# A change to a kernel

A Trainium2 kernel in raw Bass. Each change is traced through the code before it is run; then its result is given, and at the end why.

## The inputs

From the reference program:

~~~python
kernel_name = 'mk_seq_postln_d1_jaxref_r4_6ea376'
~~~

The reference program's inputs, by name, type and shape:

~~~text
L0_attn_x: float32 [1, 4096, 256]
L0_attn_Wqkv_w: float32 [256, 256]
L0_attn_Wqkv_b: float32 [256]
L0_attn_U: float32 [16, 32]
L0_attn_Wo_w: float32 [256, 256]
L0_ffn_w1_w: float32 [1024, 256]
L0_ffn_w1_s: float32 [1024]
L0_ffn_w2_w: float32 [1024, 256]
L0_ffn_w2_s: float32 [1024]
L0_ffn_h1_w: float32 [1024, 1024]
L0_ffn_h1_s: float32 [1024]
L0_ffn_h2_w: float32 [1024, 1024]
L0_ffn_h2_s: float32 [1024]
L0_ffn_w3_w: float32 [256, 1024]
L0_ffn_w3_s: float32 [256]
~~~

## The kernel

This version passes the check below. Parts that the changes do not touch are left out, as marked.

~~~python
import itertools
from contextlib import ExitStack
import numpy as np
import concourse.bass as bass
from concourse import mybir
F32, F32R, BF16, I32 = mybir.dt.float32, mybir.dt.float32r, mybir.dt.bfloat16, mybir.dt.int32
ALU = mybir.AluOpType
ACT = mybir.ActivationFunctionType
AX = mybir.AxisListType
P = 128
N, D, H = 4096, 256, 16
DK = D // H
HALF = DK // 2
NT = N // P
QW = 512
NQ = N // QW
TQ = QW // P
HT = NT // H
KT = N // P
DC = D // P
# ... lines 21 to 25 left out
KQ = 8
KEYS = KQ * P
QPB = KT // KQ
PAIRS = 2 * KT
NB_ALL = NQ * NBLK
SLOTS = 3
RING = 6
ROUND = 1.5 * 2.0 ** 23
EPS = 1e-5
YS = 2
XB, FB = 3, 4
WCHUNKS = (2 * DC * HID + 2 * HC * HID + HC * D) // QW
# ... lines 38 to 63 stand in the diff
           25: ((22, 1), (24, 0), (30, 3))}
LATE_BLOCKS = range(8, NB_ALL - 1)
LATE = [KT * _b + _u for _b in LATE_BLOCKS for _u in LATE_AT]
LATE_NUMBER = {_u: _k for _k, _u in enumerate(LATE)}
PLACES = {}
for _b in LATE_BLOCKS:
    for _u, _at in LATE_AT.items():
        for _what, (_v, _place) in zip((0, 1, "sums"), _at):
            PLACES.setdefault((KT * _b + _v, _place), []).append((_what, KT * _b + _u))
ACT_PAIRS = [(_u, _s) for _u in range(NB_ALL * KT) for _s in range(1 if _u in LATE_NUMBER else 2)]
# ... lines 74 to 86 left out
class Steps:
    def __init__(self, eng, sem, base=0):
        self.eng, self.sem, self.base, self.n = eng, sem, base, 0
    def did(self, ins):
        ins.then_inc(self.sem, 1)
        self.n += 1
    def settle(self):
        self.eng.wait_ge(self.sem, self.base + self.n)
def postln_block(nc, a, out):
    ctx = ExitStack()
    with ctx:
        def sb(name, shape, dt):
            return ctx.enter_context(nc.sbuf_tensor(name, shape, dt))
        def sem(name):
            return ctx.enter_context(nc.semaphore(name))
        KSD = nc.dram_tensor("KSD", (H, 2 * DK + 1, N), F32).ap()
        QSD = nc.dram_tensor("QSD", (H, 2 * DK + 2, N), F32).ap()
        ident = sb("ident", [P, P], F32)
        identb = sb("identb", [P, P], BF16)
        sgn = sb("sgn", [P, 2, DC, D], BF16)
        alpha = sb("alpha", [P, 2, D], F32)
# ... lines 108 to 112 left out
        sm = sb("sm", [P, 8, H], F32)
# ... lines 114 to 116 left out
        yq = sb("yq", [P, TQ, D], F32)
        same = sb("same", [P, QW], F32)
        flag = sb("flag", [1, 2], I32)
        epsc = sb("epsc", [P, 1], F32)
# ... lines 121 to 140 left out
        with ExitStack() as life:
# ... lines 142 to 145 left out
            PB, KSL, QSL, V17, accS, Y, LS, rl, first_y, first_x = scope(
                ("PB", [P, RING, 2 * QW], F32),
                ("KSL", [P, 2, 2, KEYS], F32R),
                ("QSL", [P, 2, 2, QW], F32R),
                ("V17", [P, NT, H, DK + 1], F32),
                ("accS", [P, QW], F32),
                ("Y", [P, YS, H, DK], F32),
                ("LS", [P, NB_ALL, H], F32),
                ("rl", [P, H], F32),
                ("first_y", [P, TQ * D], F32),
                ("first_x", [P, TQ, D], F32))
            mlp[True] = mlp_memory(True, weights)
            first_x1T = mlp[True][9]
            first_qb = first_y[:, 0:TQ * D // 2].bitcast(BF16).rearrange("p (i d) -> p i d", d=D)
# ... lines 160 to 166 stand in the diff
            ("rq", [P, TQ, H, DK], F32), ("rk", [P, TQ, H, DK], F32), ("rkT", [P, 2, QW], F32),
            ("sqq", [P, 2, QW], F32R), ("sqk", [P, 2, QW], F32R),
# ... lines 169 to 188 stand in the diff
        setup_full, setup_read = sem("setup_full"), sem("setup_read")
        q_high, k_high, q_abs, k_abs = sem("q_high"), sem("k_high"), sem("q_abs"), sem("k_abs")
        consts_ready, dve_s = sem("consts_ready"), sem("dve_s")
        q_first, consts_first = sem("q_first"), [sem(f"consts_first{k}") for k in range(2)]
        k_first = [sem(f"k_first{k}") for k in range(2)]
        q_out, k_out = [sem(f"q_out{g}") for g in range(NQ)], [sem(f"k_out{g}") for g in range(NQ)]
# ... lines 195 to 210 left out
        def wait_alone(eng, *waits):
            waits = [(sem, value if isinstance(value, int) else eng.to_reg(value)) for sem, value in waits]
            eng.wait_ge(consts_in, 16)
            for sem, value in waits:
                eng.wait_ge(sem, value)
        first, again = attempt("first", 3 * DK + 1), attempt("again", 3 * DK + 2)
# ... lines 217 to 288 left out
        def attend_act(act, at, n0, blocks, one):
            for pair in range(2 * blocks * KT):
                act.wait_ge(at["scores_ready"], n0 * PAIRS + (pair + 1 + one))
                if pair >= RING or one:
                    act.wait_ge(at["probs_free"], n0 * KT + (max(0, (pair - RING) // 2 + 1) + one))
# ... lines 294 to 296 left out
        def attend_dve(v, at, n0, blocks, one):
            sums = accS[:, :].rearrange("p (b f) -> p b f", f=VW)
            for b in range(blocks):
                s = Steps(v, at["dve_step"], n0 * 2 + (2 * b + 2 * one))
                v.wait_ge(at["probs_free"], n0 * KT + (b * KT + KT + one))
                if b > 0 or one:
                    v.wait_ge(at["y_ready"], n0 + (b + one))
                v.transpose(accS[:, :], ACC).then_inc(at["acc_saved"], 1)
# ... lines 305 to 310 left out
                v.tensor_tensor(Y[:, b % YS, :, :], sums[:, :, 0:DK], rl[:, :].unsqueeze(2).to_broadcast([P, H, DK]),
                                ALU.mult).then_inc(at["y_ready"], 1)
        y_rows = a["y"].rearrange("(n r) (q c) -> n (r q) c", n=NB_ALL, c=H * DK)
        def load_keys(sp, at, q, hb, rows=(0, 1)):
            k = q % QPB
            ks = KSD.rearrange("(s e) r k -> e r s k", e=2)
            for e in rows:
                for r0, r1, to in ((0, 2 * DK, 0), (DK, 2 * DK, 2 * DK)):
                    sp.dma_start(KSL[64 * e + to:64 * e + to + r1 - r0, q % 2, :, :].bitcast(F32),
                                 ks[e, r0:r1, 2 * hb:2 * hb + 2, k * KEYS:(k + 1) * KEYS]).then_inc(at["k_in"][q % 2], 16)
        def load_consts(sp, q, hb, came):
            ks = KSD.rearrange("(s e) r k -> e r s k", e=2)
            for e in range(2):
                sp.dma_start(KSL[64 * e + 3 * DK:64 * e + 3 * DK + 1, q % 2, :, :].bitcast(F32),
                             ks[e, 2 * DK:2 * DK + 1, 2 * hb:2 * hb + 2, 0:KEYS]).then_inc(came, 16)
        def load_queries(sp, at, b, hb, j, came=None):
            qs = QSD.rearrange("(s e) r k -> e r s k", e=2)
            for e in range(2):
                for r0, r1, to in ((0, DK, 0), (0, at["rows"] - DK, DK)):
                    sp.dma_start(QSL[64 * e + to:64 * e + to + r1 - r0, b % 2, :, :].bitcast(F32),
                                 qs[e, r0:r1, 2 * hb:2 * hb + 2, bass.ds(j * QW, QW)]).then_inc(came or at["q_in"][b % 2], 16)
        def attend_sp(sp, at, n0, j0, blocks, one):
# ... lines 333 to 344 left out
            for q in range(blocks * QPB):
                if q >= 2:
                    sp_wait(at["scores_ready"], n0 * PAIRS + ((q - 1) * 2 * KQ + one))
                load_keys(sp, at, q, q // QPB % NBLK)
                b = q // QPB
                if q % QPB == 1:
                    if b > 0:
                        spill(b - 1)
                    if b + 1 < blocks:
                        load_queries(sp, at, b + 1, (b + 1) % NBLK, j0 + (b + 1) // NBLK)
# ... lines 355 to 367 stand in the diff
                for k in range(TQ):
                    for c in range(DC):
                        ins = pe.transpose(turned[:, k * DC + c, :], qb[:, k, c * P:(c + 1) * P], identb[:, :])
            elif what == PR:
                pe.wait_ge(qT_saved, g + 1)
                for k in range(2):
                    for c in range(DC):
                        ins = pe.matmul(bank[:, k * D:(k + 1) * D], qTb[:, (2 * i + k) * DC + c, :], sgn[:, 0, c, :],
                                        start=c == 0, stop=c == DC - 1)
            elif what in (KT_, QT_):
                src, ready = (rk, rk_ready) if what == KT_ else (rq, rq_ready)
                pe.wait_ge(ready, 2 * g + 2)
                for k in range(TQ):
                    ins = pe.transpose(bank[:, k * P:(k + 1) * P], src[:, k, 8 * i:8 * i + 8, :].rearrange("p a f -> p (a f)"),
# ... lines 382 to 388 stand in the diff
                for half in range(2):
                    ins = pe.matmul(bank[0:H, :], nbk[:, half, :], src[:, half, :], start=half == 0, stop=half == 1)
            elif what == KM:
# ... lines 392 to 397 stand in the diff
                    eng.wait_ge(k_first[k], 64)
# ... lines 399 to 405 stand in the diff
            use = USE[what, i, g]
            bank = PS[:, bank_number[use], :]
            if what in (XT, KT_, KG, QT_):
                act.wait_ge(setup_full, use + 1)
                if what == XT:
                    if g:
                        act.wait_ge(setup_full, USE[PR, 1, g - 1] + 1)
                    act.copy(qTb[:, :, :].rearrange("p a b -> p (a b)"), bank.bitcast(BF16)).then_inc(qT_saved, 1)
                elif what == KT_:
                    if g:
# ... lines 416 to 430 stand in the diff
                    act.wait_ge(setup_full, USE[QN, 0, g - 1] + 1)
                act.activation(sqq[:, :, :], qhl[:, 0, :, :].bitcast(F32), ACT.Abs).then_inc(q_abs, 1)
        def quantise(v, s, g):
            m = mx[:, g % 2, :, :]
            src = xg[:, g % 2, :, :]
            v.wait_ge(x_in[g % 2], 16 * (g // 2) + 16)
            s.did(v.tensor_reduce(m[:, 0, :], src, AX.X, ALU.max, apply_absolute_value=True))
            s.settle()
            maxima(v, s, m)
            for i in range(TQ):
                ins = v.tensor_scalar(xq[:, i, :], src[:, i, :], m[:, 1, i:i + 1], 7.0, ALU.mult, ALU.mult)
            ins.then_inc(x_used, 1)
            v.wait_ge(x_used, g + 1)
            if g:
                v.wait_ge(setup_full, USE[XT, 0, g - 1] + 1)
            v.tensor_scalar(qb[:, :, :], xq[:, :, :], ROUND, -ROUND, ALU.add, ALU.add).then_inc(q_ready, 1)
            v.wait_ge(q_ready, g + 1)
        def rotate_queries(v, s, g):
# ... lines 449 to 457 left out
            if g:
                v.wait_ge(setup_full, USE[QT_, 1, g - 1] + 1)
            v.tensor_tensor(rq[:, :, :, 0:HALF], t[0], t[1], ALU.subtract).then_inc(rq_ready, 1)
            v.tensor_tensor(rq[:, :, :, HALF:DK], t[2], t[3], ALU.add).then_inc(rq_ready, 1)
        def keys_of(x):
            return x.rearrange("p i c f -> p (i c) f").rearrange("p (h k) f -> p h k f", h=TQ // HT)
        def rotate_keys(v, s, g):
# ... lines 465 to 472 left out
            for k, (x, y) in enumerate(((even, cos), (odd, sin), (even, sin), (odd, cos))):
                s.did(v.tensor_tensor(t[k], x, y, ALU.mult))
            s.settle()
            if g:
                v.wait_ge(setup_full, USE[KT_, 1, g - 1] + 1)
            v.tensor_tensor(rkv[:, :, :, 0:HALF], t[0], t[1], ALU.subtract).then_inc(rk_ready, 1)
            v.tensor_tensor(rkv[:, :, :, HALF:DK], t[2], t[3], ALU.add).then_inc(rk_ready, 1)
        def setup_dve(v, s, what, i, g):
            use = USE[what, i, g]
            bank = PS[:, bank_number[use], :]
            before = use < len(BEFORE)
# ... lines 484 to 489 stand in the diff
                    if g:
# ... lines 491 to 496 stand in the diff
                v.wait_ge(setup_full, use + 1)
                for k in range(2):
                    ins = v.scalar_tensor_tensor(xq[:, 2 * i + k, :], bank[:, k * D:(k + 1) * D],
                                                 m[:, 2, 2 * i + k:2 * i + k + 1], alpha[:, 0, :], ALU.mult, ALU.mult)
                ins.then_inc(setup_read, 1)
                if i == 1:
                    v.wait_ge(setup_read, use + 1)
                    v.tensor_tensor(V17[:, g * TQ:(g + 1) * TQ, :, 0:DK], xq[:, :, :].rearrange("p i (c f) -> p i c f", f=DK),
                                    bias[:, :].rearrange("p (c f) -> p c f", f=DK).unsqueeze(1).to_broadcast([P, TQ, H, DK]),
                                    ALU.add).then_inc(proj_saved, 1)
                    v.wait_ge(proj_saved, g + 1)
# ... lines 508 to 535 stand in the diff
                    v.wait_ge(q_out[g - 1], 80)
                v.tensor_copy(sqr[:, :], bank[0:H, :]).then_inc(setup_read, 1)
            elif what == KN:
                v.wait_ge(setup_full, use + 1)
                v.tensor_reduce(kmp[:, 2 * g:2 * g + 2], bank[0:H, :].rearrange("p (u k) -> p u k", u=2), AX.X,
                                ALU.max).then_inc(setup_read, 1)
            elif what == KM:
                v.wait_ge(setup_full, use + 1)
                v.tensor_reduce(kmp[:, H:H + 1], bank[0:H, 0:H], AX.X, ALU.max).then_inc(setup_read, 1)
                v.wait_ge(setup_read, use + 1)
# ... lines 546 to 554 stand in the diff
                    rotate_queries(v, s, n)
        def store_keys(eng, g, p, halves=(0, 1)):
# ... lines 557 to 585 stand in the diff
                             sqr[:, :].bitcast(F32)).then_inc(q_out[g], 16)
            if what == KM:
                b = g // 2
                if b == 0:
                    return
                sp.wait_ge(consts_ready, b + 1)
                store_consts(sp, b)
        def store_consts(eng, b):
            eng.dma_start(KSD[BL * b:BL * b + BL, 2 * DK:2 * DK + 1, 0:KEYS].rearrange("h a k -> (h a) k"),
                          kcr[BL * b:BL * b + BL, :].bitcast(F32)).then_inc(consts_out[b], 16)
        x_rows = a["x"].rearrange("(t p) d -> p t d", p=P)
        def load_x(sp, g):
            sp.dma_start(xg[:, g % 2, :, :], x_rows[:, g * TQ:(g + 1) * TQ, :]).then_inc(x_in[g % 2], 16)
# ... lines 599 to 615 left out
        def late_scores_pe(pe, at, unit, e):
# ... lines 617 to 620 left out
            if n == 0 and e == 0:
                pe.wait_ge(setup_read, len(USE))
# ... lines 623 to 643 left out
        def first_pe(pe, at):
# ... lines 645 to 650 left out
            pe.wait_ge(setup_read, len(BEFORE))
# ... lines 652 to 656 left out
            for unit in range(NB_ALL * KT):
# ... lines 658 to 671 left out
                if n == FIRST_W:
                    pe.wait_ge(fx1T_split, 2)
                    pe.wait_ge(least_weight, 1)
                    pe.transpose(MISC[0:1, 0:P], sm[:, 5, 1:2], ident[:, :]).then_inc(weights_T, 1)
                place(unit, 2)
                if unit % KT == 0:
                    pe.wait_ge(at["acc_saved"], unit // KT + 1)
# ... lines 679 to 698 left out
        def exponentials_dve(v, s, unit):
            k = LATE_NUMBER[unit]
            for e in range(2):
                v.wait_ge(poly_scores, 2 * k + e + 1)
                v.tensor_scalar(ey[:, e * QW:(e + 1) * QW], MISC, LOG2E, -126.0, ALU.mult, ALU.max).then_inc(poly_read, 1)
# ... lines 704 to 718 left out
            v.scalar_tensor_tensor(late_dve[k % 2], ey, POW2[0], et, ALU.add, ALU.mult).then_inc(poly_ready, 1)
            v.wait_ge(poly_ready, k + 1)
        def check_dve(v, s, n):
# ... lines 722 to 729 left out
            v.nop().then_inc(weights_checked, 1)
            if n + 1 in itertools.accumulate(WPIECES) and ready is not w_in[True][2]:
                v.nop().then_inc(ready, 1)
        def first_dve(v, s, at):
            e, c, f = Steps(v, dve_e), Steps(v, dve_w), Steps(v, dve_f)
            for unit in range(NB_ALL * KT):
# ... lines 736 to 755 left out
                if n == FIRST_W:
# ... lines 757 to 759 left out
                    v.tensor_scalar(flag[:, 1:2], sm[0:1, 6, 1:2], -1.0, 1.0, ALU.mult, ALU.add).then_inc(exact_ready, 1)
# ... lines 761 to 1028 left out
        def feed_sp(sp, exact):
# ... lines 1030 to 1035 left out
            def load_x(g):
                k = g % XB * TQ
                for s in range(4):
                    sp.dma_start(xb[s * VW:(s + 1) * VW, k:k + TQ, :], x_v[g, s]).then_inc(x_back, 16)
# ... lines 1040 to 1060 left out
        def feed_pe(pe, exact):
# ... lines 1062 to 1098 left out
            def layer23(g, l, between):
                for o in range(HC):
                    if o >= 4:
                        pe.wait_ge(read[l], g * HC + o - 3)
                    bank = o + 5 if l == 2 else 7 + o // 2
# ... lines 1104 to 1140 left out
            if exact:
                for done in (yT_ready, o_ready, x1T_ready):
                    pe.nop().then_inc(done, 1)
# ... lines 1144 to 1152 left out
        def feed_act(act, exact):
            _, _, _, SL, hf, _, _, _, hidden, x1p = mlp[exact]
            x1_whole = SL[:, :, :] if exact else x1p[:, 0, :, :]
            def sqrt(call, slots):
                act.wait_ge(var_ready, call)
                act.activation(rs[:, 0, slots[0]:slots[-1] + 1, :], mv[:, slots[0]:slots[-1] + 1, :, 1], ACT.Sqrt,
                               bias=epsc[:, :]).then_inc(std_ready, 1)
            def part_o(g):
                act.wait_ge(yT_ready, g + 1)
                act.copy(qTb[:, :, :], MISCB[:, 0:8, :]).then_inc(yT_saved, 1)
# ... lines 1163 to 1186 left out
            if exact:
                for done in (yT_saved, std_ready, x1T_saved):
                    act.nop().then_inc(done, 1)
# ... lines 1190 to 1198 left out
        def feed_dve(v, exact):
            xb, yb, qb2, SL, hf, _, _, _, hidden, x1p = mlp[exact]
            def split(sf, whole, parts, ready):
                sf.did(v.tensor_copy(parts[0], whole))
                sf.settle()
                v.tensor_tensor(parts[1], whole, parts[0], ALU.subtract).then_inc(ready, 1)
# ... lines 1205 to 1211 left out
            def part_y(sf, g):
# ... lines 1213 to 1221 left out
                v.tensor_scalar(qb2[:, :, :], yq[:, :, :], ROUND, -ROUND, ALU.add, ALU.add).then_inc(y_ready, 1)
# ... lines 1223 to 1257 left out
            def gate(sf, g):
                for o in range(HC):
                    v.wait_ge(silu_saved, g * HC + o + 1)
                    v.scalar_tensor_tensor(hf[:, o % FB, :] if exact else hidden[0][:, 0, o, :], PS[:, 2 * (o % 2) + 1, :], s12[:, 1, o:o + 1],
                                           SL[:, o % 2, :], ALU.mult, ALU.mult).then_inc((l_read if exact else l_saved)[0], 1)
# ... lines 1263 to 1265 left out
            def residual(sf, g):
                xg = xb[:, bass.ds(g % XB * TQ, TQ), :]
                v.wait_ge(l_ready[3], g + 1)
                v.tensor_tensor(yq[:, :, :], out_bank, s3[:, :].unsqueeze(1).to_broadcast([P, TQ, D]),
                                ALU.mult).then_inc(l_saved[3], 1)
# ... lines 1271 to 1291 left out
            if exact:
                for done in (y_ready, var_ready, x1_ready, x1_split):
                    v.nop().then_inc(done, 1)
# ... lines 1295 to 1301 left out
            with v.Fori(1, NQ - 1) as g:
                k = body(g, True, False, (g - 1) * K + n)
                assert k == K, k
            n += (NQ - 2) * K
            n += body(NQ - 1, False, False, n)
            norms(Steps(v, dve_f, n), NQ + 2, None, NQ - 1)
        def first_keys(eng, e):
# ... lines 1309 to 1328 stand in the diff
                    sp.wait_ge(first["y_out"][k], 16 * (NB_ALL // 2))
                sp.wait_ge(attended, 1)
                feed_sp(sp, exact)
            def again_sp(sp):
                for k in range(2):
                    sp.wait_ge(first["y_out"][k], 16 * (NB_ALL // 2))
                maxima_sp(sp)
                sp.wait_ge(again["dve_step"], 2)
                with sp.Fori(0, NQ) as j:
                    attend_sp(sp, again, j * NBLK, j, NBLK, 1)
                for k in range(2):
                    sp.wait_ge(again["y_out"][k], 16 * (NB_ALL // 2) + 1)
                first_chunk_sp(sp)
            then_mlp(sp, mlp_sp, again_sp)
# ... lines 1343 to 1348 stand in the diff
            for q in range(2):
                for h in range(BL):
                    s, e = divmod(h, 2)
                    pool.dma_start(KSL[64 * e + 3 * DK:64 * e + 3 * DK + 1, q, s, :].bitcast(F32),
                                   kcr[h:h + 1, :].bitcast(F32)).then_inc(consts_first[q], 16)
            store_consts(pool, 0)
            pool.wait_ge(setup_read, len(USE))
            pool.wait_ge(q_out[NQ - 1], 80)
            pool.wait_ge(k_out[NQ - 1], 128)
            pool.wait_ge(consts_out[NBLK - 1], 16)
            for n in range(WCHUNKS):
                pool.wait_ge(first["probs_free"], IN_RING[CHECK_UNITS[n]] - PIECES + 1)
                if n >= PIECES:
                    pool.wait_ge(weights_checked, n - PIECES + 1)
                pool.dma_start(weight_piece(True, n)[0], a["mlp"][:, n * QW:(n + 1) * QW]).then_inc(wc_in[n % PIECES], 16)
            pool.wait_ge(late_free, len(LATE))
            unit = KT * (NB_ALL - 1)
            for n in range(WCHUNKS):
                piece, ready = weight_piece(True, n)
                if ready is w_in[True][2]:
                    unit += 1
                    pool.wait_ge(first["probs_free"], IN_RING[unit])
                    pool.dma_start(piece, a["mlp"][:, n * QW:(n + 1) * QW]).then_inc(ready, 16)
            def mlp_pool(pool, exact):
                pool.wait_ge(attended, 1)
                feed_pool(pool, exact)
            then_mlp(pool, mlp_pool, lambda pool: None)
# ... lines 1376 to 1400 stand in the diff
            def again_pe(pe):
                maxima_pe(pe)
                pe.nop().then_inc(again["scores_ready"], 1)
                pe.nop().then_inc(again["probs_free"], 1)
                with pe.Fori(0, NQ) as j:
                    attend_pe(pe, again, j * NBLK, NBLK, 1)
                first_chunk_again_pe(pe)
            pe.wait_ge(sums_checked, 1)
            pe.transpose(MISC[0:1, 0:P], sm[:, 5, 0:1], ident[:, :]).then_inc(sums_T, 1)
            then_mlp(pe, feed_pe, again_pe)
        @block.scalar
        def _(act):
            for dst, src in ((ident[:, :], a["ident"]), (gblk[:, :], a["mask"]), (UTt[:, :], a["UT"])):
                act.dma_start(dst, src).then_inc(consts_in, 16)
            for dst, src in ((bias[:, :], a["bias"]), (rotk[:, :, :], a["rotk"]), (rotq[:, :, :, :], a["rotq"]),
                             (s3[:, :], a["s3"]), (s12[:, :, :], a["s12"])):
# ... lines 1417 to 1426 stand in the diff
                with act.Fori(0, NQ) as j:
                    attend_act(act, again, j * NBLK, NBLK, 1)
            then_mlp(act, feed_act, again_act)
        @block.vector
        def _(v):
            s = Steps(v, dve_p)
# ... lines 1433 to 1476 stand in the diff
            first_dve(v, s, first)
            v.wait_ge(sums_T, 1)
            v.tensor_reduce(sm[0:1, 6, 0:1], MISC[0:1, 0:P], AX.X, ALU.min).then_inc(sums_checked, 1)
            v.wait_ge(sums_checked, 2)
            v.tensor_scalar(flag[:, 0:1], sm[0:1, 6, 0:1], -1.0, 1.0, ALU.mult, ALU.add).then_inc(flag_ready, 1)
            def mlp_dve(v, exact):
                v.nop().then_inc(attended, 1)
                feed_dve(v, exact)
            def again_dve(v):
# ... lines 1486 to 1489 left out
                v.memset(ACC, 0.0).then_inc(again["acc_saved"], 2)
                v.nop().then_inc(again["y_ready"], 1)
                for k in range(YS):
                    v.nop().then_inc(again["y_out"][k], 1)
# ... lines 1494 to 1497 left out
def kernel(**inputs):
# ... lines 1499 to 1507 left out
    rq = rot_tables(p[:, None] + P * np.arange(NT)[None, :])
    rk = rot_tables(H * (p[:, None, None] + P * np.arange(HT)[None, :, None]) + np.arange(H)[None, None, :])
    def rows(w, n):
# ... lines 1511 to 1538 left out
~~~

## The check

Each version is built for the chip and then run in the instruction-level simulator with its race detector on. The run must end, and the outputs must be finite and agree with the reference within bounds. A version can fail by a data race, a semaphore race, a deadlock, NaN or inf, wrong values, a read of memory that it has not written, or a refusal by the build. The simulator fills memory that was never written with NaN and refuses most reads of bytes that still belong to an earlier tile. The race detector takes semaphore waits and drains, with what follows from them, as order. Queue order serves between TensorE's matmuls and transposes, except in the row-tile case below; on another engine it does not order a compute instruction's write after an earlier compute instruction's read, whatever the distance. It also counts as data races, when nothing orders them, two engines on one PSUM bank and 32-partition quadrant, reads included; two matmuls from different row tiles of one tiling mode into one bank and quadrant; and two Pool instructions in which different Q7 cores both read or both write the same 16 partitions, the cores being counted from each operand's start partition. A wait on an engine's compute instruction covers its earlier compute instructions. Most reads of SBUF or PSUM bytes last written under another tensor's name are refused, padding included.

## Change 1, to the kernel above

~~~diff
--- before.py
+++ after.py
@@ -38,26 +38,26 @@
 SUM_LOW, SUM_HIGH = 1e-26, 1e37
 SHIFT = 0.04
 WPIECES = [2 * DC * HID // QW, HC * HID // QW, HC * HID // QW, HC * D // QW]
-XT, PR, KT_, KG, KN, KM, QT_, QN = "XT", "PR", "KT", "KG", "KN", "KM", "QT", "QN"
-BEFORE = [(XT, 0, 0), (PR, 0, 0), (PR, 1, 0), (KT_, 0, 0), (KT_, 1, 0), (XT, 0, 1), (KG, 0, 0), (KG, 1, 0),
-          (QT_, 0, 0), (QT_, 1, 0), (PR, 0, 1), (PR, 1, 1), (KN, 0, 0), (QN, 0, 0), (KT_, 0, 1), (KT_, 1, 1),
-          (KG, 0, 1), (KG, 1, 1), (KN, 0, 1), (KM, 0, 1), (XT, 0, 2), (PR, 0, 2), (PR, 1, 2)]
+XT, PR, KT_, KG, KN, KM, QT_, QN, WS, WT = "XT", "PR", "KT", "KG", "KN", "KM", "QT", "QN", "WS", "WT"
+BEFORE = [(XT, 0, 0), (PR, 0, 0), (PR, 1, 0), (XT, 0, 1), (PR, 0, 1), (PR, 1, 1), (KT_, 0, 0), (KT_, 1, 0), (KG, 0, 0),
+          (KG, 1, 0), (KN, 0, 0), (QT_, 0, 0), (QT_, 1, 0), (QN, 0, 0), (KT_, 0, 1), (KT_, 1, 1), (KG, 0, 1), (KG, 1, 1),
+          (KN, 0, 1), (KM, 0, 1)]
 VISITS = ((XT, 0, 2), (PR, 0, 4), (PR, 1, 6), (QT_, 0, 12), (QT_, 1, 14), (QN, 0, 17), (KT_, 0, 19), (KT_, 1, 21),
           (KG, 0, 24), (KG, 1, 26), (KN, 0, 29), (KM, 0, 33))
-SETUP_AT = {3: (QT_, 0, 1), 5: (QT_, 1, 1), 8: (QN, 0, 1)}
+SETUP_AT = {3: (QT_, 0, 1), 5: (QT_, 1, 1), 8: (QN, 0, 1), 11: (WS, 0, 0), 16: (WT, 0, 0)}
 for _g in range(2, NQ):
     for _what, _i, _u in VISITS:
         if (_what, _i, _g) not in BEFORE and (_what != KM or _g % 2):
             assert _u + KT * (_g - 2) not in SETUP_AT
             SETUP_AT[_u + KT * (_g - 2)] = (_what, _i, _g)
-AFTER = {(PR, 1, 0): [("keys", 0), ("quantise", 1), ("queries", 0)], (PR, 1, 1): [("keys", 1)],
-         (QN, 0, 0): [("quantise", 2)], (PR, 1, 2): [("queries", 1)], (QT_, 1, 1): [("queries", 2)]}
+AFTER = {(PR, 1, 0): [("keys", 0)], (PR, 1, 1): [("queries", 0)], (KT_, 1, 0): [("keys", 1)],
+         (KM, 0, 1): [("quantise", 2), ("queries", 1)]}
 for _g in range(2, NQ):
     AFTER[QT_, 1, _g] = [("keys", _g)]
-    if _g > 2:
-        AFTER[PR, 1, _g] = [("queries", _g)]
+    AFTER[PR, 1, _g] = [("queries", _g)]
     if _g < NQ - 1:
         AFTER[KG, 1, _g] = [("quantise", _g + 1)]
+AFTER[QN, 0, 1] = [("means", 0)]
 USE = {_v: _k for _k, _v in enumerate(BEFORE + [SETUP_AT[_u] for _u in sorted(SETUP_AT)])}
 assert len(USE) == len(BEFORE) + len(SETUP_AT)
 LATE_AT = {1: ((0, 1), (2, 1), (11, 3)), 11: ((5, 1), (9, 1), (19, 1)), 14: ((12, 3), (17, 1), (26, 0)),
@@ -160,7 +160,7 @@
             MK, MQ, mrow = scope(("MK", [P, N], F32R), ("MQ", [P, N], F32R), ("mrow", [P, 2, P], F32R))
         with ExitStack() as life:
             mlp[False] = mlp_memory(False, weight_tiles(life, False))
-        (TD, TP, xg, xq, qb, rq, rk, rkT, sqq, sqk, qhl, khl, sqr, kcr, rotq, rotk, bias, UTt, gblk, ones, nbk,
+        (TD, TP, xg, xq, qb, rq, rk, rkT, sqq, sqk, qhl, khl, sqr, kcr, rotq, rotk, bias, UTt, gblk, gblk_1, ones, nbk,
          kmp) = scope(
             ("TD", [P, 4 * QW], F32), ("TP", [P, 4 * QW], F32),
             ("xg", [P, 2, TQ, D], F32), ("xq", [P, TQ, D], F32), ("qb", [P, TQ, D], BF16),
@@ -169,20 +169,26 @@
             ("qhl", [P, 2, 2, QW], F32R), ("khl", [P, 2, 2, QW], F32R),
             ("sqr", [H, QW], F32R), ("kcr", [H, KEYS], F32R),
             ("rotq", [P, 2, NT, HALF], F32), ("rotk", [P, 2, HT * H * HALF], F32), ("bias", [P, D], F32),
-            ("UTt", [2 * DK, P], F32), ("gblk", [P, P], F32), ("ones", [P, KEYS], F32),
+            ("UTt", [2 * DK, P], F32), ("gblk", [P, P], F32), ("gblk_1", [P, P], F32), ("ones", [P, KEYS], F32),
             ("nbk", [P, 2, H], F32R), ("kmp", [H, 4 * H], F32))
         PS = ctx.enter_context(nc.psum_tensor("PS", [P, 8, QW], F32))
         ACC, MISC = PS[:, 6, :], PS[:, 7, :]
         MISCB = MISC.bitcast(BF16).rearrange("p (a b) -> p a b", b=P)
         SGNB = PS[:, 4, :].bitcast(BF16).rearrange("p (a b) -> p a b", b=P)
-        W = TD[:, 0:1024].rearrange("p (w c d) -> p w c d", w=2, d=D)
-        WA = TD[:, 1024:2048].rearrange("p (w c d) -> p w c d", w=2, d=D)
-        WB = TP[:, 0:1024].rearrange("p (w c d) -> p w c d", w=2, d=D)
-        WSG = TP[:, 1024:1536].bitcast(BF16).rearrange("p (w c d) -> p w c d", w=2, d=D)
+        flat = yq[:, :, :].rearrange("p i d -> p (i d)")
+        W = [w.rearrange("p (c d) -> p c d", d=D) for w in (TD[:, 0:512], flat[:, 0:512])]
+        WA = [w.rearrange("p (c d) -> p c d", d=D) for w in (TD[:, 512:1024], flat[:, 512:1024])]
+        WB = [w.rearrange("p (c d) -> p c d", d=D) for w in (TP[:, 0:512], same[:, :])]
+        WSG = [w.bitcast(BF16).rearrange("p (c d) -> p c d", d=D) for w in (TP[:, 512:768], accS[:, 0:256])]
+        khl_1 = [w.bitcast(F32R).rearrange("p (i k) -> p i k", k=QW) for w in (
+            first_y[:, :], first_x[:, :, :].rearrange("p i d -> p (i d)"))]
+        khl_0 = [khl[:, p, :, :] for p in range(2)]
+        qhl_0 = [qhl[:, p, :, :] for p in range(2)]
         wc = [yq[:, :, :].rearrange("p i d -> p (i d)")[:, k * QW:(k + 1) * QW] for k in range(2)]
         wc16 = [qTb[:, 4 * k:4 * k + 4, :].rearrange("p a b -> p (a b)") for k in range(2)]
-        consts_in, tables_in, weights_in, x_in = sem("consts_in"), sem("tables_in"), sem("weights_in"), [sem(f"x_in{k}") for k in range(2)]
-        dve_set, pe_set = sem("dve_set"), sem("pe_set")
+        consts_in, tables_in, weights_in, x_in = (sem("consts_in"), sem("tables_in"), [sem(f"weights_in{k}") for k in range(2)],
+                                                  [sem(f"x_in{k}") for k in range(2)])
+        dve_set, pe_set, pool_set, dve_o = sem("dve_set"), sem("pe_set"), sem("pool_set"), sem("dve_o")
         dve_p, dve_c = sem("dve_p"), sem("dve_c")
         x_used, q_ready, proj_saved, qT_saved = sem("x_used"), sem("q_ready"), sem("proj_saved"), sem("qT_saved")
         rq_ready, rk_ready, rk_saved = sem("rq_ready"), sem("rk_ready"), sem("rk_saved")
@@ -355,13 +361,50 @@
             spill(blocks - 1)
         BANKS = (7, 0, 1, 2, 3, 4, 5)
         bank_number = {use: BANKS[use % len(BANKS)] if use < len(BEFORE) else 7 for use in USE.values()}
+        O_MEANS, O_SIGNS = 4, 11
+        S_MEANS, S_SIGNS = 4, 10
         bank_before = {use: max([k for k in range(use) if bank_number[k] == bank_number[use]], default=-1)
                        for use in USE.values()}
+        def means_pe(pe, k, total, rows):
+            pe.matmul(total, ones[:, 0:P], sm[:, 0, k * DC:(k + 1) * DC], start=True, stop=True)
+            for c in range(DC):
+                ins = pe.matmul(rows[:, c * P:(c + 1) * P], ones[:, 0:P], accS[:, c * P:(c + 1) * P], start=True, stop=True)
+            return ins
+        def signs_pe(pe, k, turned):
+            for c in range(DC):
+                for r in range(DC):
+                    ins = pe.transpose(turned[:, c * 2 + r, :], WSG[k][:, r, c * P:(c + 1) * P], identb[:, :])
+            return ins
+        def sums_dve(v, s, k):
+            v.wait_ge(weights_in[k], 16)
+            s.did(v.tensor_reduce(sm[:, 0, k * DC:(k + 1) * DC], W[k], AX.X, ALU.add, apply_absolute_value=True))
+            s.settle()
+            s.did(v.tensor_scalar(sm[:, 1, k * DC:(k + 1) * DC], sm[:, 0, k * DC:(k + 1) * DC], 1.0 / D, None, ALU.mult))
+            s.settle()
+            for c in range(DC):
+                s.did(v.tensor_scalar(accS[:, c * P:(c + 1) * P], ident[:, :], sm[:, 1, k * DC + c:k * DC + c + 1], None,
+                                      ALU.mult))
+        def signs_dve(v, s, k, total):
+            s.did(v.tensor_reduce(sm[:, 2, k:k + 1], total, AX.X, ALU.add))
+            s.settle()
+            s.did(v.tensor_scalar(sm[:, 3, k:k + 1], sm[:, 2, k:k + 1], 0.05 / (D * D), None, ALU.mult))
+            s.did(v.tensor_scalar(sm[:, 3, 2 + k:3 + k], sm[:, 2, k:k + 1], -0.05 / (D * D), None, ALU.mult))
+            s.settle()
+            s.did(v.tensor_scalar(WA[k], W[k], sm[:, 3, k:k + 1], None, ALU.is_ge))
+            s.did(v.tensor_scalar(WB[k], W[k], sm[:, 3, 2 + k:3 + k], None, ALU.is_le))
+            s.settle()
+            s.did(v.tensor_tensor(WSG[k], WA[k], WB[k], ALU.subtract))
         def setup_pe(pe, what, i, g):
             use = USE[what, i, g]
             bank = PS[:, bank_number[use], :]
             if bank_before[use] >= 0:
                 pe.wait_ge(setup_read, bank_before[use] + 1)
+            if what == WS:
+                pe.wait_ge(dve_o, O_MEANS)
+                ins = means_pe(pe, 1, bank[:, 0:DC], bank[:, D:2 * D])
+            if what == WT:
+                pe.wait_ge(dve_o, O_SIGNS)
+                ins = signs_pe(pe, 1, bank.bitcast(BF16).rearrange("p (a b) -> p a b", b=P))
             if what == XT:
                 pe.wait_ge(q_ready, g + 1)
                 turned = bank.bitcast(BF16).rearrange("p (a b) -> p a b", b=P)
@@ -382,7 +425,7 @@
                                        ident[:, :])
             elif what == KG:
                 pe.wait_ge(rk_saved, 2 * g + i + 1)
-                ins = pe.matmul(bank, gblk[:, :], rkT[:, i, :], start=True, stop=True)
+                ins = pe.matmul(bank, gblk_1[:, :], rkT[:, i, :], start=True, stop=True)
             elif what in (KN, QN):
                 src, ready = (sqk, k_abs) if what == KN else (sqq, q_abs)
                 pe.wait_ge(ready, g + 1)
@@ -392,6 +435,10 @@
                 pe.wait_ge(setup_read, USE[KN, 0, g] + 1)
                 ins = pe.transpose(bank[0:H, 0:H], kmp[:, 0:H], ident[0:H, 0:H])
             ins.then_inc(setup_full, 1)
+        def parts_of(what, g):
+            if what == KG:
+                return khl_1 if g == 1 else khl_0
+            return qhl_0
         def keys_stored(eng, g):
             if g == 1:
                 for k in range(2):
@@ -399,7 +446,8 @@
             eng.wait_ge(k_out[g], 64 if g == 1 else 128)
         def stored_before(eng, what, g):
             if what == KG:
-                keys_stored(eng, g - 1)
+                if g > 1:
+                    keys_stored(eng, g - 1 if g > 2 else 0)
             else:
                 eng.wait_ge(q_out[g - 1], 80)
         def setup_act(act, what, i, g):
@@ -416,15 +464,15 @@
                         act.wait_ge(setup_full, USE[KG, i, g - 1] + 1)
                     act.copy(rkT[:, i, :], bank).then_inc(rk_saved, 1)
                 else:
-                    hl, high = (khl, k_high) if what == KG else (qhl, q_high)
+                    high = k_high if what == KG else q_high
                     if i == 0 and g:
                         stored_before(act, what, g)
-                    act.copy(hl[:, 0, i, :], bank).then_inc(high, 1)
+                    act.copy(parts_of(what, g)[0][:, i, :], bank).then_inc(high, 1)
             if what == KG and i == 1:
                 act.wait_ge(k_high, 2 * g + 2)
                 if g:
                     act.wait_ge(setup_full, USE[KN, 0, g - 1] + 1)
-                act.activation(sqk[:, :, :], khl[:, 0, :, :].bitcast(F32), ACT.Abs).then_inc(k_abs, 1)
+                act.activation(sqk[:, :, :], parts_of(KG, g)[0].bitcast(F32), ACT.Abs).then_inc(k_abs, 1)
             if what == QT_ and i == 1:
                 act.wait_ge(q_high, 2 * g + 2)
                 if g:
@@ -484,6 +532,7 @@
             if what == XT:
                 if before:
                     v.wait_ge(qT_saved, g + 1)
+                    v.wait_ge(setup_read, use)
                     v.nop().then_inc(setup_read, 1)
                 else:
                     v.wait_ge(setup_full, use + 1)
@@ -491,6 +540,7 @@
                         v.wait_ge(setup_full, USE[PR, 1, g - 1] + 1)
                     v.tensor_copy(qTb[:, :, :].rearrange("p a b -> p (a b)"), bank.bitcast(BF16)).then_inc(qT_saved, 1)
                     v.wait_ge(qT_saved, g + 1)
+                    v.wait_ge(setup_read, use)
                     v.nop().then_inc(setup_read, 1)
             elif what == PR:
                 m = mx[:, g % 2, :, :]
@@ -508,28 +558,29 @@
             elif what == KT_:
                 if before:
                     v.wait_ge(rk_saved, 2 * g + i + 1)
+                    v.wait_ge(setup_read, use)
                     v.nop().then_inc(setup_read, 1)
                 else:
                     v.wait_ge(setup_full, use + 1)
                     v.tensor_copy(rkT[:, i, :], bank).then_inc(rk_saved, 1)
                     v.wait_ge(rk_saved, 2 * g + i + 1)
+                    v.wait_ge(setup_read, use)
                     v.nop().then_inc(setup_read, 1)
             elif what in (KG, QT_):
-                hl, high = (khl, k_high) if what == KG else (qhl, q_high)
+                (hi, lo), high = parts_of(what, g), k_high if what == KG else q_high
                 v.wait_ge(setup_full, use + 1)
                 if i == 0 and g:
                     stored_before(v, what, g)
                     v.wait_ge(k_abs if what == KG else q_abs, g)
                 if not before:
-                    v.tensor_copy(hl[:, 0, i, :], bank).then_inc(high, 1)
+                    v.tensor_copy(hi[:, i, :], bank).then_inc(high, 1)
                 v.wait_ge(high, 2 * g + i + 1)
-                v.tensor_tensor(hl[:, 1, i, :], bank, hl[:, 0, i, :].bitcast(F32), ALU.subtract).then_inc(setup_read, 1)
+                v.tensor_tensor(lo[:, i, :], bank, hi[:, i, :].bitcast(F32), ALU.subtract).then_inc(setup_read, 1)
                 if not before and i == 1:
                     sq, there, total = (sqk, k_abs, KN) if what == KG else (sqq, q_abs, QN)
                     if g:
                         v.wait_ge(setup_full, USE[total, 0, g - 1] + 1)
-                    v.scalar_tensor_tensor(sq[:, :, :], hl[:, 0, :, :].bitcast(F32), -1.0, hl[:, 0, :, :].bitcast(F32),
-                                           ALU.mult, ALU.max).then_inc(there, 1)
+                    v.scalar_tensor_tensor(sq[:, :, :], hi.bitcast(F32), -1.0, hi.bitcast(F32), ALU.mult, ALU.max).then_inc(there, 1)
             elif what == QN:
                 v.wait_ge(setup_full, use + 1)
                 if g:
@@ -546,9 +597,24 @@
                 if g > 1:
                     v.wait_ge(consts_out[g // 2 - 1], 16)
                 v.tensor_scalar(kcr[:, :], ones[0:H, :], kmp[:, H:H + 1], -SHIFT, ALU.mult, ALU.mult).then_inc(consts_ready, 1)
+            elif what == WS:
+                s_o = Steps(v, dve_o)
+                s_o.n = O_MEANS
+                v.wait_ge(setup_full, use + 1)
+                s_o.did(v.tensor_copy(alpha[:, 1, :], bank[:, D:2 * D]))
+                signs_dve(v, s_o, 1, bank[:, 0:DC])
+                s_o.settle()
+                v.wait_ge(setup_read, use)
+                v.nop().then_inc(setup_read, 1)
+            elif what == WT:
+                v.wait_ge(setup_full, use + 1)
+                v.tensor_copy(sgn[:, 1, :, :].rearrange("p c d -> p (c d)"),
+                              bank.bitcast(BF16)[:, 0:DC * D]).then_inc(setup_read, 1)
             for task, n in AFTER.get((what, i, g), []):
                 if task == "quantise":
                     quantise(v, s, n)
+                elif task == "means":
+                    sums_dve(v, Steps(v, dve_o), 1)
                 elif task == "keys":
                     rotate_keys(v, s, n)
                 else:
@@ -557,29 +623,28 @@
             for half in halves:
                 for u in range(2):
                     eng.dma_start(KSD[2 * g + u, (1 - p) * DK:(2 - p) * DK, half * (N // 2):(half + 1) * (N // 2)].rearrange(
-                        "f (c k) -> c f k", c=8), khl[:, p, half, u * 256:(u + 1) * 256].bitcast(F32)).then_inc(k_out[g], 16)
+                        "f (c k) -> c f k", c=8), parts_of(KG, g)[p][:, half, u * 256:(u + 1) * 256].bitcast(F32)).then_inc(k_out[g], 16)
         def store_first_keys(eng, p, q):
             for u in range(2):
                 eng.dma_start(KSD[2 + u, (1 - p) * DK:(2 - p) * DK, q * KEYS:(q + 1) * KEYS].rearrange(
-                    "f (c k) -> c f k", c=4), khl[64 * q:64 * q + 64, p, 0, u * 256:(u + 1) * 256].bitcast(F32)).then_inc(
+                    "f (c k) -> c f k", c=4), khl_1[p][64 * q:64 * q + 64, 0, u * 256:(u + 1) * 256].bitcast(F32)).then_inc(
                         k_first[q], 16)
+        def store_queries(eng, g, p):
+            for half in range(2):
+                eng.dma_start(QSD[8 * half:8 * half + 8, p * DK:(p + 1) * DK, g * QW:(g + 1) * QW],
+                              qhl[:, p, half, :].bitcast(F32)).then_inc(q_out[g], 16)
         def store_setup(sp, what, i, g):
-            if what == XT and g + 1 < NQ and g:
+            if what == XT and g + 1 < NQ:
                 sp.wait_ge(x_used, g)
                 load_x(sp, g + 1)
             if what == KG and i == 1:
                 sp.wait_ge(setup_read, USE[KG, 1, g] + 1)
-                if g == 1:
-                    store_first_keys(sp, 1, 0)
-                else:
-                    for p in range(2):
-                        store_keys(sp, g, p)
+                for p in range(2):
+                    store_keys(sp, g, p)
             if what == QT_ and i == 1:
                 sp.wait_ge(setup_read, USE[QT_, 1, g] + 1)
                 for p in range(2):
-                    for half in range(2):
-                        sp.dma_start(QSD[8 * half:8 * half + 8, p * DK:(p + 1) * DK, g * QW:(g + 1) * QW],
-                                     qhl[:, p, half, :].bitcast(F32)).then_inc(q_out[g], 16)
+                    store_queries(sp, g, p)
             if what == QN:
                 sp.wait_ge(setup_read, USE[QN, 0, g] + 1)
                 sp.dma_start(QSD[:, 2 * DK:2 * DK + 1, g * QW:(g + 1) * QW].rearrange("h a k -> (h a) k"),
@@ -1309,20 +1374,31 @@
             eng.wait_ge(k_out[0], 128)
             eng.wait_ge(k_first[0], 64)
             load_keys(eng, first, 0, 0, (e,))
-            store_first_keys(eng, 1 - e, 1)
-            store_keys(eng, 1, 1 - e, (1,))
         @block.sync
         def _(sp):
             load_x(sp, 0)
-            for k, w in enumerate(("Wqkv", "Wo")):
-                sp.dma_start(W[:, k, :, :], a[w].rearrange("(c p) d -> p c d", p=P)).then_inc(weights_in, 16)
+            sp.dma_start(W[0], a["Wqkv"].rearrange("(c p) d -> p c d", p=P)).then_inc(weights_in[0], 16)
             load_x(sp, 1)
-            for v in BEFORE:
-                store_setup(sp, *v)
-                if v == (KG, 1, 1):
-                    first_keys(sp, 0)
-                    sp.wait_ge(k_first[1], 64)
-                    load_keys(sp, first, 1, 0)
+            sp.dma_start(W[1], a["Wo"].rearrange("(c p) d -> p c d", p=P)).then_inc(weights_in[1], 16)
+            sp.wait_ge(x_used, 1)
+            load_x(sp, 2)
+            sp.wait_ge(k_high, 2)
+            store_keys(sp, 0, 0)
+            sp.wait_ge(q_high, 2)
+            store_queries(sp, 0, 0)
+            sp.wait_ge(setup_read, USE[KG, 1, 0] + 1)
+            store_keys(sp, 0, 1)
+            sp.wait_ge(setup_read, USE[QT_, 1, 0] + 1)
+            store_queries(sp, 0, 1)
+            store_setup(sp, QN, 0, 0)
+            sp.wait_ge(setup_read, USE[KG, 0, 1] + 1)
+            store_first_keys(sp, 1, 0)
+            store_first_keys(sp, 1, 1)
+            first_keys(sp, 0)
+            sp.wait_ge(setup_read, USE[KG, 1, 1] + 1)
+            store_keys(sp, 1, 1, (1,))
+            sp.wait_ge(k_first[1], 64)
+            load_keys(sp, first, 1, 0)
             first_sp(sp, first)
             def mlp_sp(sp, exact):
                 for k in range(2):
@@ -1343,6 +1419,10 @@
             sp.wait_ge(stored, 64 * NQ)
         @block.gpsimd
         def _(pool):
+            pool.memset(ones[:, :], 1.0).then_inc(pool_set, 1)
+            pool.memset(nbk[:, :, :].bitcast(F32), 0.0).then_inc(pool_set, 1)
+            pool.memset(V17[:, :, :, DK:DK + 1], 1.0).then_inc(pool_set, 1)
+            pool.memset(kmp[:, :], 0.0).then_inc(pool_set, 1)
             pool.wait_ge(q_out[0], 80)
             load_queries(pool, first, 0, 0, 0, q_first)
             pool.wait_ge(consts_ready, 1)
@@ -1376,25 +1456,15 @@
         @block.tensor
         def _(pe):
             pe.wait_ge(consts_in, 16 * 3)
+            pe.wait_ge(pool_set, 4)
+            pe.matmul(PS[:, 3, 0:P], UTt[:, :], UTt[:, :], start=True, stop=True).then_inc(pe_set, 1)
+            pe.wait_ge(dve_s, S_MEANS)
+            means_pe(pe, 0, PS[:, 0, 0:DC], PS[:, 1, 0:D]).then_inc(pe_set, 1)
             pe.wait_ge(dve_set, 1)
             setup_pe(pe, *BEFORE[0])
-            pe.wait_ge(dve_set, 3)
-            ins = pe.matmul(PS[:, 0, 0:2 * DC], ones[:, 0:P], sm[:, 0, 0:2 * DC], start=True, stop=True)
-            ins.then_inc(pe_set, 1)
-            pe.wait_ge(dve_set, 7)
-            for k in range(2):
-                for c in range(DC):
-                    ins = pe.matmul(PS[:, 1 + k, c * P:(c + 1) * P], ones[:, 0:P], accS[:, (k * DC + c) * P:(k * DC + c + 1) * P],
-                                    start=True, stop=True)
-            ins.then_inc(pe_set, 1)
-            pe.matmul(PS[:, 3, 0:P], UTt[:, :], UTt[:, :], start=True, stop=True).then_inc(pe_set, 1)
-            pe.wait_ge(dve_set, 8)
-            for k in range(2):
-                for c in range(DC):
-                    for r in range(DC):
-                        ins = pe.transpose(SGNB[:, k * 4 + c * 2 + r, :], WSG[:, k, r, c * P:(c + 1) * P], identb[:, :])
-            ins.then_inc(pe_set, 1)
-            pe.wait_ge(dve_set, 13)
+            pe.wait_ge(dve_s, S_SIGNS)
+            signs_pe(pe, 0, SGNB).then_inc(pe_set, 1)
+            pe.wait_ge(dve_set, 4)
             for v in BEFORE[1:]:
                 setup_pe(pe, *v)
             first_pe(pe, first)
@@ -1417,10 +1487,12 @@
                 act.dma_start(dst, src).then_inc(tables_in, 16)
             for v in BEFORE:
                 setup_act(act, *v)
-                if v == (KG, 1, 1):
+                if v == (KG, 0, 1):
+                    act.wait_ge(k_high, 3)
                     store_first_keys(act, 0, 0)
-                if v == (XT, 0, 2):
-                    first_keys(act, 1)
+            store_first_keys(act, 0, 1)
+            store_keys(act, 1, 0, (1,))
+            first_keys(act, 1)
             first_act(act, first)
             def again_act(act):
                 act.nop().then_inc(again["probs_ready"], 1)
@@ -1433,44 +1505,26 @@
             v.wait_ge(consts_in, 16 * 3)
             v.tensor_copy(identb[:, :], ident[:, :]).then_inc(dve_set, 1)
             at_first = Steps(v, dve_s)
-            quantise(v, at_first, 0)
-            v.memset(ones[:, :], 1.0).then_inc(dve_set, 1)
-            v.wait_ge(weights_in, 32)
-            v.tensor_reduce(sm[:, 0, 0:2 * DC], W.rearrange("p w c d -> p (w c) d"), AX.X, ALU.add,
-                            apply_absolute_value=True).then_inc(dve_set, 1)
-            s.did(v.memset(epsc[:, :], EPS))
-            s.did(v.memset(V17[:, :, :, DK:DK + 1], 1.0))
-            s.did(v.memset(nbk[:, :, :].bitcast(F32), 0.0))
-            s.did(v.memset(kmp[:, :], 0.0))
-            v.wait_ge(dve_set, 3)
-            s.did(v.tensor_scalar(sm[:, 1, 0:4], sm[:, 0, 0:4], 1.0 / D, None, ALU.mult))
-            s.settle()
-            for k in range(4):
-                v.tensor_scalar(accS[:, k * P:(k + 1) * P], ident[:, :], sm[:, 1, k:k + 1], None, ALU.mult).then_inc(dve_set, 1)
-            v.wait_ge(pe_set, 1)
-            s.did(v.tensor_reduce(sm[:, 2, 0:2], PS[:, 0, 0:4].rearrange("p (w c) -> p w c", w=2), AX.X, ALU.add))
-            s.settle()
-            s.did(v.tensor_scalar(sm[:, 3, 0:2], sm[:, 2, 0:2], 0.05 / (D * D), None, ALU.mult))
-            s.did(v.tensor_scalar(sm[:, 3, 2:4], sm[:, 2, 0:2], -0.05 / (D * D), None, ALU.mult))
-            s.settle()
-            for k in range(2):
-                s.did(v.tensor_scalar(WA[:, k, :, :], W[:, k, :, :], sm[:, 3, k:k + 1], None, ALU.is_ge))
-                s.did(v.tensor_scalar(WB[:, k, :, :], W[:, k, :, :], sm[:, 3, 2 + k:3 + k], None, ALU.is_le))
-            s.settle()
-            v.tensor_tensor(WSG, WA, WB, ALU.subtract).then_inc(dve_set, 1)
+            sums_dve(v, at_first, 0)
+            assert at_first.n == S_MEANS
+            quantise(v, s, 0)
+            v.wait_ge(pe_set, 2)
+            signs_dve(v, at_first, 0, PS[:, 0, 0:DC])
+            assert at_first.n == S_SIGNS
+            v.tensor_copy(alpha[:, 0, :], PS[:, 1, 0:D]).then_inc(dve_set, 1)
+            v.tensor_tensor(gblk_1[:, :], PS[:, 3, 0:P], gblk[:, :], ALU.mult).then_inc(dve_set, 1)
+            v.wait_ge(pe_set, 3)
+            v.tensor_copy(sgn[:, 0, :, :].rearrange("p c d -> p (c d)"),
+                          SGNB[:, 0:4, :].rearrange("p a b -> p (a b)")).then_inc(dve_set, 1)
+            v.wait_ge(dve_set, 4)
+            quantise(v, s, 1)
+            v.wait_ge(pool_set, 4)
             for half in range(2):
                 s.did(v.tensor_scalar(nbk[:, half, 8 * half:8 * half + 8], gblk[:, 0:P:DK], DK ** 0.5, None, ALU.mult))
-            s.settle()
-            v.wait_ge(pe_set, 4)
-            v.tensor_copy(alpha[:, 0, :], PS[:, 1, 0:D]).then_inc(dve_set, 1)
-            v.tensor_copy(alpha[:, 1, :], PS[:, 2, 0:D]).then_inc(dve_set, 1)
-            v.tensor_tensor(gblk[:, :], PS[:, 3, 0:P], gblk[:, :], ALU.mult).then_inc(dve_set, 1)
-            v.tensor_copy(sgn[:, :, :, :].rearrange("p w c d -> p (w c d)"),
-                          SGNB[:, 0:8, :].rearrange("p a b -> p (a b)")).then_inc(dve_set, 1)
-            v.memset(ACC, 0.0).then_inc(dve_set, 1)
-            v.wait_ge(dve_set, 13)
+            s.did(v.memset(epsc[:, :], EPS))
+            s.did(v.memset(ACC, 0.0))
+            s.settle()
             v.wait_ge(tables_in, 16 * 5)
-            s = at_first
             for k in BEFORE:
                 setup_dve(v, s, *k)
             v.nop().then_inc(first["acc_saved"], 1)
~~~

### Trace

1. The diff, hunk by hunk.
 - BEFORE shrinks to 20 uses; XT and PR of g=2 move to SETUP_AT; WS (unit 11) and WT (unit 16) are new; AFTER is rearranged.
 - `gblk_1` is added. W, WA, WB, WSG become lists: k=0 in TD/TP, k=1 in yq, `same`, accS. Group 1's key parts `khl_1` sit in first_y/first_x.
 - Semaphores: weights_in becomes two; pool_set and dve_o are new.
 - New helpers means_pe, signs_pe, sums_dve, signs_dve; setup_pe gains WS/WT; KG multiplies by gblk_1.
 - `keys_stored` at g=2 looks at group 0. ACT and DVE use `parts_of`. DVE nops gain `v.wait_ge(setup_read, use)`.
 - SP, ACT, Pool, PE and DVE prologues are rewritten.

2. Schedule. Uses: XT00=0, PR00=1, PR10=2, XT01=3, PR01=4, PR11=5, KT=6,7, KG=8,9, KN=10, QT=11,12, QN=13, KT1=14,15, KG1=16,17, KN1=18, KM=19. Banks from (7,0,1,2,3,4,5): use 0→7, 1→0, 4→3, 5→4, 7→7, 19→4. SETUP_AT for g=2 takes units 2,4,6,12,14,17,19,21,24,26,29; the extras 3,5,8,11,16 miss them all, so the assertion holds. Every later use is in bank 7.

3. Prologue counts. sums_dve(0) makes reduce 1, scale 2, accS 3 and 4, equal to S_MEANS. signs_dve(0) makes 5, then 6 and 7, then 8 and 9, then 10, equal to S_SIGNS. pe_set: UT 1, means 2, signs 3. dve_set: identb 1, alpha 2, gblk_1 3, sgn 4. PE needs dve_s 4, then dve_set 1 and q_ready 1 for XT00, then dve_s 10. DVE reaches each before waiting: quantise 0 precedes `v.wait_ge(pe_set, 2)`, signs precede `v.wait_ge(pe_set, 3)`. No cycle.

4. PSUM in the prologue. Do two engines meet in one bank? DVE reads banks 0, 1, 3 after pe_set 2 while PE writes bank 7 (XT00) and bank 4 (signs); ACT reads 7; ACC's memset is bank 6. PE writes bank 0 again at use 1, after `pe.wait_ge(dve_set, 4)`, which covers the DVE reads. Use 7 returns to bank 7 behind setup_read 1, and that nop follows qT_saved 1. Disjoint or ordered.

5. Pool memsets. ones, nbk, V17's ones column and kmp are written by Pool in SBUF, all from partition 0. PE waits pool_set 4 before reading ones; DVE waits it before writing nbk and reaching kmp. V17's columns 0:DK are other bytes. `s.settle()` covers nbk, epsc and ACC before the setup loop.

6. Quantise order. quantise(1) now runs before PR00; could it destroy qb or xq still needed? qb is rewritten after setup_full 1, when XT00's transposes finished. xq is read by rounding 1, fenced by q_ready 2, before PR rewrites it. mx is indexed g%2. quantise(2) needs x_in[0] 32: SP issues load_x(2) after x_used 1, and XT02's visit loads x(3) after x_used 2. Rotations still come as keys 0, queries 0, keys 1, queries 1, queries 2, keys 2, as before, so left-out waits on their temporaries see the same counts.

7. Do the W aliases collide? W[0], WA[0], WB[0], WSG[0] fill TD 0:1024 and TP 0:768. Rotation overwrites them only after pe_set 3, by when PE has read WSG[0] and, through dve_s 10, DVE has read the rest. W[1] fills yq 0:512, WA[1] yq 512:1024, WB[1] `same`.

8. WS and WT. After QN01, `sums_dve(v, Steps(v, dve_o), 1)` makes 4, equal to O_MEANS. At WS: alpha copy 5, reduce 6, scalars 8, WA/WB 10, WSG 11, equal to O_SIGNS. WSG[1] overlays accS 0:256, which means_pe reads; DVE waits `setup_full, use + 1` first. Does attention write accS too early? The first transpose of ACC into accS belongs to the end of a 32-unit block; WT is at unit 16 and DVE waits its setup_full. DVE writes yq through wc only behind the Pool's weight loads, which wait for `setup_read, len(USE)`. The nop at WS follows s_o.settle() and the setup_read wait, so counts stay ordered. In bank 7, columns 0:2 and 256:512 come from matmuls with start=True; a later start clears only bits, as the Trainium skill's PSUM page says, and nothing accumulates across them.

9. Transpose layout. signs_pe writes block c*2+r from r, column block c; four blocks are 512 bf16, matching sgn[:, k] flattened (c d). WT takes `[:, 0:DC * D]`, 512. Right.

10. Keys of group 0. SP stores hi after k_high 2 and lo after setup_read 10; k_out[0] gets 8 DMAs, 128. Queries 4 plus QN 1 give q_out[0] 80. Group 2 rewrites khl after k_out[0] 128 and k_abs 2.

11. Keys of group 1. hi goes to first_y, lo to first_x, each 1024 fp32 viewed [2, 512]. SP stores lo half 0 after setup_read 17, ACT hi half 0 after k_high 3; k_first[0] and [1] each get 64. Half 1: SP after setup_read 18, ACT after its own k_high 4 wait; k_out[1] gets 64. Can SP and ACT block each other? SP waits k_first[0] and then k_first[1]; ACT's contributions need only setup_full, KN00, q_high and k_high, none dependent on those SP waits. No cycle.

12. Does removing group 1 from stored_before expose something? khl no longer holds it, so g=2 has no hazard there. first_y/first_x are next used in the first-chunk code near FIRST_W, far on. The waits for k_out[1] before key chunk 2 are in left-out first_sp lines; the old DVE wait came only with KG02 near unit 24, whereas chunk 2 is loaded around unit 8, so it never supplied that order.

13. Mixed increments. ACT raises qT_saved, k_high, k_abs, rk_saved for BEFORE and DVE afterwards; XT02 on DVE follows DVE's own wait for qT_saved 2. q_high: ACT twice, then DVE at QT01 after waiting 2. Ordered.

14. The setup tensors grow by gblk_1's 512 bytes per partition; the total cannot be formed. Operands: gblk_1 is F32 like gblk, and gblk stays the mask nbk reads. khl_1 is written as F32R by ACT/DVE and read bitcast to F32 under the same tensor name.

15. Forecast: nothing printed fails. The riskiest new access is WSG[1] over accS while PE reads it, closed by `v.wait_ge(setup_full, use + 1)` at WS. Residual doubt lies in the left-out lines handling first_y/first_x and dve_p. A pass is expected.

Verdict before the run: it passes the check (chance of passing: 82 in 100).

### Result

The version passed the check. It also gave the right result on a Trainium2 chip.

## Why change 1 passed

A near version failed with a data race:

~~~text
RaceCondition: Single-core race (core 0)
READ(first_y) without proper synchronization with prior op WRITE(first_y) which is Activation instruction #21, but this READ is only synchronized with Activation instructions through #19. The current op is SDMA packets on HWDGE queue of Activation (qActDynamicHW) engines 0,1,2,3 (#8 on engine 0).
Prior Instruction I-20037 : ACT TensorCopy wait:S[setup_full]>=17 out=[dt.float32r@first_y_set:[[1024, 128], [1, 512]]] in=[dt.float32@PS_set+512:[[4096, 128], [1, 512]]]  update:S[k_high]++1
[cut]
~~~

From that version to this one:

~~~diff
--- before.py
+++ after.py
@@ -1489,4 +1489,5 @@
                 setup_act(act, *v)
                 if v == (KG, 0, 1):
+                    act.wait_ge(k_high, 3)
                     store_first_keys(act, 0, 0)
             store_first_keys(act, 0, 1)
~~~

The tightest place is ACT's early store of group 1's high key half. In `setup_act`, use (KG, 0, 1) copies the bank with `act.copy(parts_of(what, g)[0][:, i, :], bank).then_inc(high, 1)`, whose target is `khl_1[0]` in first_y. On the same queue ACT then issues `store_first_keys(act, 0, 0)`, a DMA that reads those bytes. Issue order on ACT does not show that the copy has finished. `act.wait_ge(k_high, 3)` does: KG of group 0 raises k_high to 2, and this copy makes it 3.

The near version lacks only that line, and its message names the pair: the write is the ACT TensorCopy waiting for setup_full 17 (use 16, which is KG 0 of group 1) that updates k_high; the read is a DMA on ACT's queue, synchronized with ACT only through #19, while the copy is #21.

The deciding rule is in the message, and the DMA material agrees in substance: engines and DMAs are ordered by semaphores. The other ACT stores follow `act.wait_ge(k_high, 2 * g + 2)`, which is 4 at KG 1 of group 1. SP's stores of the low part wait for setup_read: `USE[KG, 0, 1] + 1`, 17, for half 0, and `USE[KG, 1, 1] + 1`, 18, for half 1. No run shows the missing wait on the chip; stale keys there are likely.

The trace in hindsight. Step 11 decided it: it ties ACT's hi half 0 store to k_high 3, the very wait the near version lacks. Step 15 named accS under WSG[1] as the riskiest access instead; that one closes too, but the run points at first_y.



Steps 6, 8 and 12 lean partly on left-out lines: the rotation temporaries, the first pass's writes to accS and yq, and first_sp's key waits with first_y's later use. The pass settles these doubts for the simulator, and the correct chip run supports them.

To carry over. When a store moves up to directly follow the engine copy that fills its source, check that the queue issuing the DMA waits on that copy's semaphore count or on that of a later compute instruction of the copying engine (or, where the same engine issues both, that it drains first), even when the same engine issues both.
